# A change to a kernel

A Trainium2 kernel in raw Bass. Each change is traced through the code before it is run; then its result is given, and at the end why.

## The inputs

The reference program's inputs, by name, type and shape:

~~~text
x: float32 [4, 512, 256]
ctx_1024: float32 [4, 512, 256]
fside_BxSxS2_0: float32 [4, 512, 512]
mask_BxSxS2_ik1: int32 [4, 512, 512]
L0_attn_a_param: float32 [256]
L0_attn_w_in: float32 [8, 32, 32]
L0_attn_w_a: float32 [8, 32, 32]
L0_xattn_in_proj_w: float32 [768, 256]
L0_xattn_in_proj_b: float32 [768]
L0_xattn_out_w: float32 [256, 256]
L0_xattn_out_b: float32 [256]
L0_ffn_W_fc: float32 [1024, 256]
L0_ffn_b_fc: float32 [1024]
L0_ffn_A_fc: float32 [16, 256]
L0_ffn_B_fc: float32 [1024, 16]
L0_ffn_W_proj: float32 [256, 1024]
L0_ffn_b_proj: float32 [256]
L0_ffn_A_proj: float32 [16, 1024]
L0_ffn_B_proj: float32 [256, 16]
L1_attn_in_proj_weight: float32 [768, 256]
L1_attn_in_proj_bias: float32 [768]
L1_attn_out_proj_weight: float32 [256, 256]
L1_attn_out_proj_bias: float32 [256]
L1_xattn_wq_k: float32 [256, 256]
L1_xattn_wq_b: float32 [256]
L1_xattn_wk_k: float32 [256, 256]
L1_xattn_wk_b: float32 [256]
L1_xattn_wv_k: float32 [256, 256]
L1_xattn_wv_b: float32 [256]
L1_xattn_wo_k: float32 [256, 256]
L1_xattn_wo_b: float32 [256]
L1_ffn_g1: float32 [256]
L1_ffn_Wq: float32 [256, 256]
L1_ffn_Wdkv: float32 [256, 128]
L1_ffn_Wuk: float32 [128, 256]
L1_ffn_Wuv: float32 [128, 256]
L1_ffn_Wo: float32 [256, 256]
L1_ffn_g2: float32 [256]
L1_ffn_gate_w: float32 [256, 8]
L1_ffn_w1: float32 [8, 256, 512]
L1_ffn_w2: float32 [8, 512, 256]
~~~

## The kernel

This version passes the check below. Parts that the changes do not touch are left out, as marked.

~~~python
import concourse.bass as bass
from concourse import mybir
from contextlib import ExitStack
F32 = mybir.dt.float32
BF16 = mybir.dt.bfloat16
I32 = mybir.dt.int32
ALU = mybir.AluOpType
ACT = mybir.ActivationFunctionType
AX = mybir.AxisListType
P = 128
NB, S, D = 4, 512, 256
H, HD = 16, 16
NT = S // P
NC = D // P
G, J = 4, 4
F = 1024
NF = F // P
R = 16
LAT = 128
NE, EH = 8, 512
NH = EH // P
BANK = 512
QSCALE = 0.25
LN_EPS, RMS_EPS = 1e-5, 1e-6
LORA_SCALING = 2.0
QMAX = 127.0
ROUND = 1.5 * 2.0 ** 23
NEG = -998244352.0
LOWEST = -3.0e38
RMAX = bass.bass_isa.ReduceOp.max
Q_PARTS = (0, 0, 1, 1, 0, 2)
K_PARTS = (0, 1, 0, 1, 2, 0)
ROWS = len(Q_PARTS) * HD
Q_SLOPE = ROWS
K_SLOPE = ROWS + 3
ALL_ROWS = ROWS + 9
CLAMPED = {h: (0 if h < 7 else 1 if h < 9 else 2, 3 if h % 2 == 0 else 2) for h in range(11)}
CLAMP_AT = {}
# ... lines 39 to 42 left out
CLAMP_COLS = _at
PACK = [
    ("gates", 2 * NC * P), ("a_param", NC),
    ("l0_q", NC * D), ("l0_k", NC * D), ("l0_v", NC * D), ("l0_o", G * D),
    ("l0_qb", NC), ("l0_kb", NC), ("l0_vb", D), ("l0_ob", D),
    ("fc", NC * F), ("fc_b", NF), ("proj", NF * D), ("proj_b", D),
    ("l1_q", NC * D), ("l1_k", NC * D), ("l1_v", NC * D), ("l1_o", G * D),
    ("l1_qb", NC), ("l1_kb", NC), ("l1_vb", D), ("l1_ob", D),
    ("x_q", NC * D), ("x_k", NC * D), ("x_v", NC * D), ("x_o", G * D),
    ("x_qb", NC), ("x_kb", NC), ("x_vb", D), ("x_ob", D),
    ("m_q", NC * D), ("m_lat", NC * LAT), ("m_k", D), ("m_v", D), ("m_o", G * D),
    ("g1", D), ("g2", D), ("router", NC * NE), ("ident", P), ("before", NE * NE),
]
PACK_AT, _at = {}, 0
# ... lines 57 to 59 left out
PACK_COLS = _at
CONST = {"ident": 0, "tri_q": P, "tri_k": 2 * P}
CONST_COLS = 3 * P
WINDOW, ALIBI, MASKED, CAUSAL = range(4)
STEPS = {WINDOW: 1, ALIBI: NT, MASKED: NT, CAUSAL: NT}
KINDS = (WINDOW, ALIBI, MASKED, CAUSAL)
QUADS_BEFORE = {WINDOW: 0, ALIBI: G, MASKED: G * 5, CAUSAL: G * 9}
QUADS = G * 13
def corrections(h, q):
    first, n = CLAMPED.get(h, (NT, 0))
    return [(d, CLAMP_AT[h] + m * (S - first * P) + (d - first) * P) for d in range(first, q + 1) for m in range(n)]
# ... lines 71 to 90 left out
class Events:
    def __init__(self, ctx, nc, name, per_turn, once=0):
        self.sem = ctx.enter_context(nc.semaphore(name))
        self.per_turn, self.once, self.name = per_turn, once, name
    def at(self, turn, count):
        return turn * self.per_turn + (self.once + count)
class Steps:
    def __init__(self, counted):
        self.counted, self.count, self.turn = counted, 0, None
    def one(self):
        self.count += 1
        return 1
    def so_far(self):
        return self.count if self.turn is None else self.counted.at(self.turn, self.count)
    def begin(self, turn):
        assert self.count == self.counted.once, (self.counted.name, "once", self.count)
        self.count, self.turn = 0, turn
    def end(self):
        assert self.count == self.counted.per_turn, (self.counted.name, "per turn", self.count)
VECTOR_ONCE, VECTOR_TURN = 25, 185
ACT_ONCE, ACT_TURN = 3, 1
def decoder(nc, ins, out):
    ctx = ExitStack()
    with ctx:
        def sb(name, shape, dt=F32):
            return ctx.enter_context(nc.sbuf_tensor(name, shape, dt))
        def events(name, per_turn, once=0):
            return Events(ctx, nc, name, per_turn, once)
# ... lines 119 to 130 left out
        side = sb("side", [P, max(CLAMP_COLS // 2, 2 * NT * S + NT * S // 2)])
        w1 = sb("w1", [P, 2, NC, EH])
        w2 = sb("w2", [P, 2, NH, D])
        mx = sb("mx", [P, G, NT, J])
        mr = sb("mr", [P, NT, J])
        mp = sb("mp", [P, G, NT, 3, J], BF16)
        mrow = sb("mrow", [3 * J, S], BF16)
        stats = sb("stats", [P, NT, 6])
        mv = sb("mv", [P, NT, 2])
        ve = sb("ve", [P, NT])
        rstd = sb("rstd", [P, NT])
        half = sb("half", [P, NT])
        small = sb("small", [P, 24])
        logit = sb("logit", [P, 4, NT * NE])
        spare = sb("spare", [P, 88])
        comb = sb("comb", [P, NT, NE])
        gat = sb("gat", [P, 3, NT])
        ps = ctx.enter_context(nc.psum_tensor("ps", [P, 8 * BANK], F32))
        def bank(b, n=1):
            return ps[:, b * BANK:(b + n) * BANK]
        def w(name):
            at, n = PACK_AT[name]
            return pack[:, at:at + n]
        def w3(name, a):
            return w(name).rearrange("p (a n) -> p a n", a=a)
        def part(at, *dims):
            n = 1
            for d in dims:
                n *= d
            v = big[:, at:at + n]
            if len(dims) == 2:
                return v.rearrange("p (a b) -> p a b", a=dims[0])
            return v.rearrange("p (a b c) -> p a b c", a=dims[0], b=dims[1])
        tg = part(0, 2, NC, S)
        dec = part(2048, NC, S)
        stp = part(3072, NC, S)
        gx = part(4096, NC, S)
        st = part(5120, NC, S)
        qk = part(0, 2, NC, S)
        parts = big[:, 2048:2048 + 3072].bitcast(BF16).rearrange(
            "p (o i c s) -> p o i c s", o=2, i=3, c=NC)
        hid = part(0, NF, S)
        prob = part(0, 4, J, S)
        rank = big[:, 7168:7168 + 2 * NT * NE * NE].rearrange("p (a n) -> p a n", a=2)
        qtmp = big[:, 0:2048]
        lora = big[0:R, 2048:2048 + 2 * (D + F)]
        clamp = side[:, 0:CLAMP_COLS // 2].bitcast(BF16)
        grp = side[:, 0:NT * S].rearrange("p (a s) -> p a s", a=NT)
        neg = side[:, NT * S:2 * NT * S].rearrange("p (a s) -> p a s", a=NT)
        negt = side[:, 2 * NT * S:2 * NT * S + NT * S // 2].bitcast(BF16).rearrange(
            "p (a s) -> p a s", a=NT)
        rinv = xt[:, 0, :]
        base = ct[:, :, :].rearrange("p c (t d) -> p (c t) d", d=D)
        recip = y[:, 2:4, :].rearrange("p a n -> p (a n)")
        identf = w("ident")
        identb = const[:, CONST["ident"]:CONST["ident"] + P]
        tri_q = const[:, CONST["tri_q"]:CONST["tri_q"] + P]
        tri_k = const[:, CONST["tri_k"]:CONST["tri_k"] + P]
        s_w = events("weights_loaded", 0, 16)
        s_c = events("constants_loaded", 0, 16 * 5)
        s_set = events("buffers_set", 0, 4)
        s_amax = events("weight_max", 0, 2)
        s_amaxall = events("weight_max_everywhere", 0, 2)
        s_lora = events("lora_product", 0, 4)
        s_loraused = events("lora_used", 0, 4)
        s_sp = events("softplus_exp", 0, 2)
        s_prep = events("weights_prepared", 0, 1)
        s_x = events("inputs_loaded", 16 * 2)
        s_alibi = events("alibi_loaded", 16 * 2)
        s_side = events("group_and_mask_loaded", 16 * 3)
        s_vec = events("vector_steps", VECTOR_TURN, VECTOR_ONCE)
        s_act = events("scalar_steps", ACT_TURN, ACT_ONCE)
        s_gates = events("gates_ready", 1)
        s_decay = events("decay_ready", 1)
        s_sq = events("decay_squared", 1)
        s_mult = events("step_ready", 1)
        s_rg = events("recurrence_done", 1)
        s_z = events("output_tile_ready", 6 * NT)
        s_var = events("variance_ready", 8)
        s_rstd = events("rstd_ready", 8)
        s_norm = events("normalised_tile", 8 * NT)
        s_xtp = events("transposed", 6)
        s_xt = events("feature_major_ready", 6)
        s_bias = events("residual_plus_bias", 4)
        s_proj = events("projection_ready", 12)
        s_lat = events("latent_ready", 1)
        s_latc = events("latent_copied", 1)
        s_f = events("q_or_k_float", 2 * 4)
        s_p = [events(f"part_{i}_ready", 2 * 4) for i in range(3)]
        s_negt = events("mask_turned", 1)
        s_sum = events("latent_attention_added", 1)
        s_op = events("operands_loaded", 16 * 12 * 4)
        s_va = events("values_ready", 4)
        s_s = events("scores_ready", J * QUADS)
        s_max = events("maximum_taken", J * QUADS)
        s_mp = events("maximum_split", 4 * G)
        s_mt = events("maximum_transposed", 4 * G)
        s_mc = events("maximum_copied", 4 * G)
        s_md = events("maximum_in_operand", 16 * 4 * G)
        s_t = events("key_major_ready", 2 * QUADS)
        s_exp = events("exp_done", 2 * QUADS)
        s_pg = events("grouped_ready", G * NT)
        s_pv = events("values_summed", QUADS)
        s_o = events("heads_normalised", 4 * G)
        s_h = events("hidden_ready", NF + NE * NH)
        s_hc = events("hidden_done", NF + NE * NH)
        s_router = events("router_ready", 1)
        s_dif = events("router_shifted", 1)
        s_rexp = events("router_exp", 1)
        s_e = events("expert_tile", NE * NT)
        s_ec = events("expert_added", NE * NT)
        s_w1 = events("expert_loaded", 16 * 2 * NE)
        s_ss = events("squares_summed", 2)
        s_out = events("stored", 16)
        def quad(kind, g, s):
            return QUADS_BEFORE[kind] + g * STEPS[kind] + s
        block = ctx.enter_context(nc.Block())
        @block.sync
        def _(sp):
            sp.dma_start(pack[:, :], ins["pack"]).then_inc(s_w.sem, 16)
            sp.dma_start(lora, ins["lora"]).then_inc(s_c.sem, 16)
            sp.dma_start(const[:, :], ins["const"]).then_inc(s_c.sem, 16)
            sp.dma_start(ks[ROWS:ALL_ROWS, :, :], ins["k_rows"]).then_inc(s_c.sem, 16)
            sp.dma_start(qs[K_SLOPE:K_SLOPE + 3, :, :], ins["one_rows"]).then_inc(s_c.sem, 16)
            sp.dma_start(half[:, :], ins["half"]).then_inc(s_c.sem, 16)
            with sp.Fori(0, NB) as turn:
                def expert(e):
                    sp.dma_start(w1[:, e % 2, :, :], ins["w1"][e]).then_inc(s_w1.sem, 16)
                    sp.dma_start(w2[:, e % 2, :, :], ins["w2"][e]).then_inc(s_w1.sem, 16)
                def one(name):
                    return ins[name][bass.ds(turn, 1)].rearrange("a p n m -> (a p) n m")
                x_in, c_in = one("x"), one("c")
                sp.dma_start(xt[:, :, :], x_in).then_inc(s_x.sem, 16)
                sp.dma_start(ct[:, :, :], c_in).then_inc(s_x.sem, 16)
                sp.dma_start(clamp, ins["clamp"]).then_inc(s_alibi.sem, 16)
                expert(0)
                expert(1)
                for a, kind in enumerate(KINDS):
                    if kind == ALIBI:
                        sp.wait_ge(s_pv.sem, s_pv.at(turn, QUADS_BEFORE[ALIBI]))
                        sp.dma_start(qs[Q_SLOPE:Q_SLOPE + 3, :, :], ins["q_rows"]).then_inc(s_alibi.sem, 16)
                    if kind == MASKED:
                        sp.wait_ge(s_pv.sem, s_pv.at(turn, QUADS_BEFORE[MASKED]))
                        g_in, m_in, mt_in = one("group"), one("mask"), one("mask_t")
                        sp.dma_start(neg.bitcast(I32), m_in).then_inc(s_side.sem, 16)
                        sp.dma_start(grp.bitcast(I32), mt_in).then_inc(s_side.sem, 16)
                        sp.wait_ge(s_negt.sem, s_negt.at(turn, 1))
                        sp.dma_start(grp, g_in).then_inc(s_side.sem, 16)
                    for o, dst, slots in ((0, qs, Q_PARTS), (1, ks, K_PARTS)):
                        for i in range(3):
                            sp.wait_ge(s_p[i].sem, s_p[i].at(turn, 2 * a + o + 1))
                            for slot in range(6):
                                if slots[slot] == i:
                                    sp.dma_start(dst[slot * HD:(slot + 1) * HD, :, :], parts[:, o, i, :, :])\
                                      .then_inc(s_op.sem, 16)
                    at = Q_SLOPE + 6 if kind == ALIBI else ROWS
                    for g in range(G):
                        sp.wait_ge(s_mc.sem, s_mc.at(turn, G * a + g + 1))
                        sp.dma_start(qs[at:at + 3, J * g:J * g + J, :], mrow[:, :]).then_inc(s_md.sem, 16)
                for e in range(2, NE):
                    sp.wait_ge(s_e.sem, s_e.at(turn, NT * (e - 1)))
                    expert(e)
                o_out = out[bass.ds(turn, 1)].rearrange("a p n m -> (a p) n m")
                sp.wait_ge(s_norm.sem, s_norm.at(turn, 8 * NT))
                sp.dma_start(o_out, x[:, :, :]).then_inc(s_out.sem, 16)
                stored = sp.snap(s_out.at(turn, 16))
                sp.wait_ge(s_w.sem, 16)
                sp.wait_ge(s_out.sem, stored)
        @block.tensor
        def _(pe):
            def product(dst, lhs_rhs):
                for i, (lhs, rhs) in enumerate(lhs_rhs):
                    ins_ = pe.matmul(dst, lhs, rhs, start=(i == 0), stop=(i == len(lhs_rhs) - 1))
                return ins_
            pe.wait_ge(s_c.sem, 16 * 5)
            pe.wait_ge(s_w.sem, 16)
            a_fc, b_fc = lora[:, 0:D], lora[:, D:D + F]
            a_pr, b_pr = lora[:, D + F:D + 2 * F], lora[:, D + 2 * F:2 * D + 2 * F]
            for c in range(NC):
                for n in range(F // BANK):
                    i = pe.matmul(bank(2 * c + n), a_fc[:, c * P:(c + 1) * P], b_fc[:, n * BANK:(n + 1) * BANK],
                                  start=True, stop=True)
            i.then_inc(s_lora.sem, 1)
            for f in range(NF):
                i = pe.matmul(ps[:, 4 * BANK + f * D:4 * BANK + (f + 1) * D], a_pr[:, f * P:(f + 1) * P], b_pr,
                              start=True, stop=True)
            i.then_inc(s_lora.sem, 1)
            pe.wait_ge(s_prep.sem, 1)
            with pe.Fori(0, NB) as turn:
                gates = w("gates").rearrange("p (g c n) -> p g c n", g=2, c=NC)
                pe.wait_ge(s_x.sem, s_x.at(turn, 16 * 2))
                for g in range(2):
                    for c in range(NC):
                        i = pe.matmul(bank(2 * g + c), gates[:, g, c, :], xt[:, c, :], start=True, stop=True)
                i.then_inc(s_gates.sem, 1)
                pe.wait_ge(s_rg.sem, s_rg.at(turn, 1))
                for t in range(NT):
                    for c in range(NC):
                        i = pe.transpose(ps[:, 4 * BANK + t * D + c * P:4 * BANK + t * D + (c + 1) * P],
                                         xt[:, c, t * P:(t + 1) * P], identf)
                    i.then_inc(s_z.sem, 1)
                def to_feature_major(n, norm, src):
                    for t in range(NT):
                        pe.wait_ge(s_norm.sem, s_norm.at(turn, NT * norm + t + 1))
                        for c in range(NC):
                            i = pe.transpose(ps[:, (6 + c) * BANK + t * P:(6 + c) * BANK + (t + 1) * P],
                                             src[:, t, c * P:(c + 1) * P], identf)
                    i.then_inc(s_xtp.sem, 1)
                    pe.wait_ge(s_xt.sem, s_xt.at(turn, n + 1))
                def project(a, q, k, v, q_src, kv_src, nk=NC):
                    for c in range(NC):
                        i = product(bank(c), [(q[:, n, c * P:(c + 1) * P], q_src[:, n, :]) for n in range(NC)])
                    i.then_inc(s_proj.sem, 1)
                    for c in range(NC):
                        i = product(bank(2 + c), [(k[:, n, c * P:(c + 1) * P], kv_src[:, n, :]) for n in range(nk)])
                    i.then_inc(s_proj.sem, 1)
                    for t in range(NT):
                        i = product(ps[:, 4 * BANK + t * D:4 * BANK + (t + 1) * D],
                                    [(kv_src[:, n, t * P:(t + 1) * P], v[:, n, :]) for n in range(nk)])
                    i.then_inc(s_proj.sem, 1)
                def attend(a, kind):
                    rows = ALL_ROWS - 3 if kind == ALIBI else ROWS
                    pe.wait_ge(s_op.sem, s_op.at(turn, 16 * 12 * (a + 1)))
                    pe.wait_ge(s_va.sem, s_va.at(turn, a + 1))
                    if kind == ALIBI:
                        pe.wait_ge(s_alibi.sem, s_alibi.at(turn, 32))
                    score, key = J * QUADS_BEFORE[kind], 2 * QUADS_BEFORE[kind]
                    for what, g, s in steps_of(kind):
                        heads = range(J * g, J * g + J)
                        if what == "S":
                            for h in heads:
                                if score >= 2:
                                    pe.wait_ge(s_max.sem, s_max.at(turn, score - 1))
                                dst = bank(score % 2)
                                if kind == WINDOW:
                                    for q in range(NT):
                                        t = slice(q * P, (q + 1) * P)
                                        i = pe.matmul(dst[:, t], qs[0:rows, h, t], ks[0:rows, h, t], start=True, stop=True)
                                elif kind == CAUSAL:
                                    t = slice(s * P, (s + 1) * P)
                                    pe.matmul(dst[:, 0:(s + 1) * P], qs[0:rows, h, t], ks[0:rows, h, 0:(s + 1) * P],
                                              start=True, stop=False)
                                    i = pe.matmul(dst[:, t], identb, tri_q, start=False, stop=True)
                                else:
                                    t = slice(s * P, (s + 1) * P)
                                    fix = corrections(h, s) if kind == ALIBI else []
                                    i = pe.matmul(dst, qs[0:rows, h, t], ks[0:rows, h, :], start=True, stop=not fix)
                                    for m, (d, col) in enumerate(fix):
                                        i = pe.matmul(dst[:, (s - d) * P:(s - d + 1) * P], clamp[:, col:col + P], identb,
                                                      start=False, stop=(m == len(fix) - 1))
                                i.then_inc(s_s.sem, 1)
                                score += 1
                        elif what == "M":
                            pe.wait_ge(s_mp.sem, s_mp.at(turn, G * a + g + 1))
                            if g > 0:
                                pe.wait_ge(s_mc.sem, s_mc.at(turn, G * a + g))
                            rows_out = bank(2).bitcast(BF16)
                            for q in range(NT):
                                i = pe.transpose(rows_out[0:3 * J, q * P:(q + 1) * P],
                                                 mp[:, g, q, :, :].rearrange("p i j -> p (i j)"), identb)
                            i.then_inc(s_mt.sem, 1)
                        elif what == "T":
                            pe.wait_ge(s_md.sem, s_md.at(turn, 16 * (G * a + g + 1)))
                            for n in range(J):
                                h = J * g + n
                                if n % 2 == 0 and key >= 2:
                                    pe.wait_ge(s_exp.sem, s_exp.at(turn, key - 1))
                                dst = bank(4 + 2 * (key % 2) + n % 2)
                                if kind == WINDOW:
                                    for q in range(NT):
                                        t = slice(q * P, (q + 1) * P)
                                        i = pe.matmul(dst[:, t], ks[0:rows + 3, h, t], qs[0:rows + 3, h, t], start=True, stop=True)
                                else:
                                    t = slice(s * P, (s + 1) * P)
                                    lo = s * P if kind == CAUSAL else 0
                                    d, np_ = CLAMPED.get(h, (NT, 0)) if kind == ALIBI else (NT, 0)
                                    fixed = [(d, p) for p in range(np_) if d + s < NT]
                                    if kind == MASKED:
                                        pe.matmul(dst, identb, negt[:, s, :], start=True, stop=False)
                                    i = pe.matmul(dst[:, lo:S], ks[0:rows + 3, h, t], qs[0:rows + 3, h, lo:S],
                                                  start=(kind != MASKED), stop=(kind != CAUSAL and not fixed))
                                    if kind == CAUSAL:
                                        i = pe.matmul(dst[:, t], identb, tri_k, start=False, stop=True)
                                    for m, (d, p) in enumerate(fixed):
                                        width = S - d * P
                                        col = CLAMP_AT[h] + p * width
                                        i = pe.matmul(dst[:, (d + s) * P:S], identb, clamp[:, col:col + S - (d + s) * P],
                                                      start=False, stop=(m == len(fixed) - 1))
                                if n % 2 == 1:
                                    i.then_inc(s_t.sem, 1)
                                    key += 1
                        else:
                            q_ = quad(kind, g, s)
                            pe.wait_ge(s_exp.sem, s_exp.at(turn, 2 * (q_ + 1)))
                            if kind == MASKED:
                                pe.wait_ge(s_pg.sem, s_pg.at(turn, NT * g + s + 1))
                            if s == 0 and (a or g):
                                pe.wait_ge(s_o.sem, s_o.at(turn, G * a + g))
                            slot = q_ % 2 if kind == MASKED else q_ % 3
                            first, last = s == 0, s == STEPS[kind] - 1
                            if kind == WINDOW:
                                for q in range(NT):
                                    t = slice(q * P, (q + 1) * P)
                                    for n in range(J):
                                        i = pe.matmul(bank(3)[32 * n:32 * n + 32, t], va[:, q, J * g + n, :],
                                                      prob[:, slot, n, t], start=True, stop=True, tile_position=(0, 32 * n))
                            elif kind == MASKED:
                                for n in range(J):
                                    pe.matmul(bank(3)[32 * n:32 * n + 32, :], ones[:, :], prob[:, slot, n, :],
                                              start=first, stop=False, tile_position=(0, 32 * n), skip_group_check=True)
                                for n in range(J):
                                    i = pe.matmul(bank(3)[32 * n:32 * n + 16, :], va[:, s, J * g + n, 0:HD],
                                                  prob[:, 2 + slot, n, :], start=False, stop=last,
                                                  tile_position=(0, 32 * n), skip_group_check=True)
                            else:
                                lo = s * P if kind == CAUSAL else 0
                                for n in range(J):
                                    i = pe.matmul(bank(3)[32 * n:32 * n + 32, lo:S], va[:, s, J * g + n, :],
                                                  prob[:, slot, n, lo:S], start=first, stop=last, tile_position=(0, 32 * n))
                            i.then_inc(s_pv.sem, 1)
                def project_out(a, wo):
                    pe.wait_ge(s_o.sem, s_o.at(turn, G * (a + 1)))
                    for t in range(NT):
                        i = product(ps[:, 4 * BANK + t * D:4 * BANK + (t + 1) * D],
                                    [(ot[:, g, t * P:(t + 1) * P], wo[:, g, :]) for g in range(G)])
                        i.then_inc(s_z.sem, 1)
                to_feature_major(0, 0, x)
                project(0, w3("l0_q", NC), w3("l0_k", NC), w3("l0_v", NC), xt, ct)
                attend(0, WINDOW)
                project_out(0, w3("l0_o", G))
                to_feature_major(1, 1, x)
                fc, proj = w3("fc", NC), w3("proj", NF)
                for m in range(NF):
                    if m >= 4:
                        pe.wait_ge(s_hc.sem, s_hc.at(turn, m - 3))
                    i = product(bank(m % 4), [(fc[:, n, m * P:(m + 1) * P], xt[:, n, :]) for n in range(NC)])
                    i.then_inc(s_h.sem, 1)
                pe.wait_ge(s_hc.sem, s_hc.at(turn, NF))
                for t in range(NT):
                    i = product(ps[:, 4 * BANK + t * D:4 * BANK + (t + 1) * D],
                                [(hid[:, m, t * P:(t + 1) * P], proj[:, m, :]) for m in range(NF)])
                    i.then_inc(s_z.sem, 1)
                to_feature_major(2, 2, x)
                project(1, w3("l1_q", NC), w3("l1_k", NC), w3("l1_v", NC), xt, xt)
                attend(1, ALIBI)
                project_out(1, w3("l1_o", G))
                to_feature_major(3, 3, x)
                project(2, w3("x_q", NC), w3("x_k", NC), w3("x_v", NC), xt, ct)
                pe.wait_ge(s_negt.sem, s_negt.at(turn, 1))
                attend(2, MASKED)
                project_out(2, w3("x_o", G))
                to_feature_major(4, 5, y)
                product(bank(6), [(w3("m_lat", NC)[:, n, :], xt[:, n, :]) for n in range(NC)]).then_inc(s_lat.sem, 1)
                pe.wait_ge(s_latc.sem, s_latc.at(turn, 1))
                lat = ct[:, 0:1, :]
                project(3, w3("m_q", NC), w3("m_k", 1), w3("m_v", 1), xt, lat, nk=1)
                attend(3, CAUSAL)
                project_out(3, w3("m_o", G))
                to_feature_major(5, 6, y)
                router = w3("router", NC)
                for t in range(NT):
                    i = product(bank(6)[:, t * NE:(t + 1) * NE], [(xt[:, n, t * P:(t + 1) * P], router[:, n, :]) for n in range(NC)])
                i.then_inc(s_router.sem, 1)
                def up(e):
                    pe.wait_ge(s_w1.sem, s_w1.at(turn, 32 * (e + 1)))
                    for m in range(NH):
                        pe.wait_ge(s_hc.sem, s_hc.at(turn, NF + NH * e + m - 3))
                        i = product(bank(m), [(w1[:, e % 2, n, m * P:(m + 1) * P], xt[:, n, :]) for n in range(NC)])
                        i.then_inc(s_h.sem, 1)
                def down(e):
                    pe.wait_ge(s_hc.sem, s_hc.at(turn, NF + NH * (e + 1)))
                    if e == 1:
                        pe.wait_ge(s_dif.sem, s_dif.at(turn, 1))
                    for t in range(NT):
                        if e >= 2:
                            pe.wait_ge(s_ec.sem, s_ec.at(turn, NT * (e - 2) + 2 * (t // 2) + 2))
                        b = (4 if e % 2 == 0 else 6) * BANK
                        i = product(ps[:, b + t * D:b + (t + 1) * D],
                                    [(hid[:, NH * (e % 2) + m, t * P:(t + 1) * P], w2[:, e % 2, m, :]) for m in range(NH)])
                        i.then_inc(s_e.sem, 1)
                up(0)
                for e in range(NE):
                    if e + 1 < NE:
                        up(e + 1)
                    down(e)
        @block.scalar
        def _(act):
            step = Steps(s_act)
            act.wait_ge(s_sp.sem, 1)
            act.activation(small[:, 2:4], small[:, 0:2], ACT.Exp, scale=-1.0).then_inc(s_act.sem, step.one())
            act.wait_ge(s_act.sem, step.so_far())
            act.activation(small[:, 4:6], small[:, 2:4], ACT.Copy, bias=1.0).then_inc(s_act.sem, step.one())
            act.wait_ge(s_act.sem, step.so_far())
            act.activation(small[:, 6:8], small[:, 4:6], ACT.Ln).then_inc(s_act.sem, step.one())
            act.wait_ge(s_prep.sem, 1)
            with act.Fori(0, NB) as turn:
                step.begin(turn)
                act.wait_ge(s_gates.sem, s_gates.at(turn, 1))
                act.activation(tg.rearrange("p g c s -> p (g c s)"), bank(0, 4), ACT.Tanh, scale=0.5).then_inc(s_act.sem, step.one())
                act.wait_ge(s_act.sem, step.so_far())
                for c in range(NC):
                    i = act.activation(dec[:, c, :], tg[:, 1, c, :], ACT.Exp, bias=small[:, 12 + c:13 + c],
                                       scale=small[:, 12 + c:13 + c])
                i.then_inc(s_decay.sem, 1)
                act.wait_ge(s_sq.sem, s_sq.at(turn, 1))
                for c in range(NC):
                    i = act.activation(stp[:, c, :], stp[:, c, :], ACT.Sqrt, bias=small[:, 14:15], scale=-0.25)
                i.then_inc(s_mult.sem, 1)
                def copy_xt(n):
                    act.wait_ge(s_xtp.sem, s_xtp.at(turn, n + 1))
                    act.activation(xt[:, :, :].rearrange("p c s -> p (c s)"), bank(6, 2), ACT.Copy).then_inc(s_xt.sem, 1)
                def squares():
                    for t in range(NT):
                        i = act.activation(big[:, 6144 + t * D:6144 + (t + 1) * D], x[:, t, :], ACT.Square, accum_out=ve[:, t:t + 1])
                    return i
                def split(a, qb, kb):
                    for o, (b, scale) in enumerate(((qb, QSCALE), (kb, 1.0))):
                        act.wait_ge(s_proj.sem, s_proj.at(turn, 3 * a + o + 1))
                        for c in range(NC):
                            bias = b[:, c:c + 1] if b is not None else 0.0
                            i = act.activation(parts[:, o, 0, c, :], bank(2 * o + c), ACT.Identity, bias=bias, scale=scale)
                        i.then_inc(s_p[0].sem, 1)
                        for c in range(NC):
                            bias = b[:, c:c + 1] if b is not None else 0.0
                            i = act.activation(qk[:, o, c, :], bank(2 * o + c), ACT.Identity, bias=bias, scale=scale)
                        i.then_inc(s_f.sem, 1)
                def attend(a, kind):
                    key = 2 * QUADS_BEFORE[kind]
                    for what, g, s in steps_of(kind):
                        if what == "M":
                            act.wait_ge(s_mt.sem, s_mt.at(turn, G * a + g + 1))
                            if a or g:
                                act.wait_ge(s_md.sem, s_md.at(turn, 16 * (G * a + g)))
                            act.activation(mrow[:, :], bank(2)[0:3 * J, :].bitcast(BF16)[:, 0:S], ACT.Copy)\
                               .then_inc(s_mc.sem, 1)
                        elif what == "T":
                            q_ = quad(kind, g, s)
                            ring = 2 if kind == MASKED else 3
                            slot = q_ % ring
                            if q_ - ring >= QUADS_BEFORE[kind]:
                                act.wait_ge(s_pv.sem, s_pv.at(turn, q_ - ring + 1))
                            lo = s * P if kind == CAUSAL else 0
                            for pair in range(2):
                                act.wait_ge(s_t.sem, s_t.at(turn, key + 1))
                                src = bank(4 + 2 * (key % 2), 2).rearrange("p (j s) -> p j s", j=2)
                                act.activation(prob[:, slot, 2 * pair:2 * pair + 2, lo:S], src[:, :, lo:S], ACT.Exp)\
                                   .then_inc(s_exp.sem, 1)
                                key += 1
                copy_xt(0)
                split(0, small[:, 8:10], w("l0_kb"))
                attend(0, WINDOW)
                copy_xt(1)
                for m in range(NF):
                    act.wait_ge(s_h.sem, s_h.at(turn, m + 1))
                    act.activation(hid[:, m, :], bank(m % 4), ACT.Gelu, bias=w("fc_b")[:, m:m + 1]).then_inc(s_hc.sem, 1)
                copy_xt(2)
                split(1, small[:, 10:12], w("l1_kb"))
                attend(1, ALIBI)
                copy_xt(3)
                split(2, small[:, 16:18], w("x_kb"))
                attend(2, MASKED)
                act.wait_ge(s_norm.sem, s_norm.at(turn, 5 * NT))
                squares().then_inc(s_ss.sem, 1)
                copy_xt(4)
                act.wait_ge(s_lat.sem, s_lat.at(turn, 1))
                act.activation(ct[:, 0, :], bank(6), ACT.Copy).then_inc(s_latc.sem, 1)
                split(3, None, None)
                attend(3, CAUSAL)
                act.wait_ge(s_sum.sem, s_sum.at(turn, 1))
                squares().then_inc(s_ss.sem, 1)
                copy_xt(5)
                act.wait_ge(s_dif.sem, s_dif.at(turn, 1))
                act.activation(logit[:, 2, :], logit[:, 1, :], ACT.Exp).then_inc(s_rexp.sem, 1)
                for e in range(NE):
                    for m in range(NH):
                        if m == 0 and e >= 2:
                            act.wait_ge(s_e.sem, s_e.at(turn, NT * (e - 1)))
                        act.wait_ge(s_h.sem, s_h.at(turn, NF + NH * e + m + 1))
                        act.activation(hid[:, NH * (e % 2) + m, :], bank(m), ACT.Silu).then_inc(s_hc.sem, 1)
                step.end()
        @block.gpsimd
# ... lines 612 to 622 left out
                def inverse_root(n):
                    pool.wait_ge(s_var.sem, s_var.at(turn, n + 1))
                    pool.tensor_tensor(rstd[:, :], ve[:, :], half[:, :], ALU.pow).then_inc(s_rstd.sem, 1)
                def add_bias(n, name):
                    pool.wait_ge(s_xtp.sem, s_xtp.at(turn, n + 1))
                    pool.tensor_tensor(x[:, :, :], x[:, :, :], w(name).rearrange("p (a n) -> p a n", a=1)
                                       .to_broadcast([P, NT, D]), ALU.add).then_inc(s_bias.sem, 1)
# ... lines 630 to 635 left out
        def _(dve):
# ... lines 637 to 683 left out
            with dve.Fori(0, NB) as turn:
                step.begin(turn)
                carried = []
                def carry():
                    dve.memset(spare[:, len(carried):len(carried) + 1], 0.0)
                    carried.append(0)
                def z(t):
                    return ps[:, 4 * BANK + t * D:4 * BANK + (t + 1) * D]
# ... lines 692 to 717 left out
                def layer_norm(n, zi):
                    for t in range(NT):
                        if t % 2 == 0:
                            dve.wait_ge(s_z.sem, s_z.at(turn, NT * zi + t + 2))
                        if zi and t == 0:
                            dve.wait_ge(s_bias.sem, s_bias.at(turn, zi))
                        if zi:
                            dve.tensor_tensor(y[:, t, :], z(t), x[:, t, :], ALU.add).then_inc(s_vec.sem, step.one())
                    if zi:
                        dve.wait_ge(s_vec.sem, step.so_far())
                    moments(n, (lambda t: y[:, t, :]) if zi else z)
                def rms_norm(n, k, gain):
                    dve.wait_ge(s_ss.sem, s_ss.at(turn, k + 1))
                    dve.tensor_scalar(ve[:, :], ve[:, :], 1.0 / D, RMS_EPS, ALU.mult, ALU.add).then_inc(s_var.sem, 1)
                    dve.wait_ge(s_rstd.sem, s_rstd.at(turn, n + 1))
                    for t in range(NT):
                        dve.scalar_tensor_tensor(y[:, t, :], x[:, t, :], rstd[:, t:t + 1], w(gain), ALU.mult, ALU.mult)\
                           .then_inc(s_norm.sem, 1)
# ... lines 736 to 833 left out
                dve.wait_ge(s_router.sem, s_router.at(turn, 1))
                dve.tensor_copy(lg, bank(6)[:, 0:NT * NE]).then_inc(s_vec.sem, step.one())
                dve.wait_ge(s_vec.sem, step.so_far())
                dve.tensor_reduce(gat[:, 0, :], lg.rearrange(te, t=NT), AX.X, ALU.max).then_inc(s_vec.sem, step.one())
                l3 = lg.rearrange(te, t=NT)
                dve.wait_ge(s_vec.sem, step.so_far())
                for t in range(NT):
                    i = dve.tensor_scalar(ld[:, t * NE:(t + 1) * NE], lg[:, t * NE:(t + 1) * NE], gat[:, 0, t:t + 1], None,
                                          ALU.subtract)
                i.then_inc(s_dif.sem, 1)
                for t in range(NT):
                    other = l3[:, t:t + 1, :].to_broadcast([P, NE, NE])
                    own = l3[:, t, :].rearrange("p (e a) -> p e a", a=1).to_broadcast([P, NE, NE])
                    for i, op in enumerate((ALU.is_gt, ALU.is_equal)):
                        dve.tensor_tensor(rank[:, i, t * NE * NE:(t + 1) * NE * NE].rearrange("p (e f) -> p e f", e=NE),
                                                    other, own, op).then_inc(s_vec.sem, step.one())
                dve.wait_ge(s_vec.sem, step.so_far())
                for t in range(NT):
                    r1 = rank[:, 1, t * NE * NE:(t + 1) * NE * NE]
                    dve.tensor_tensor(r1, r1, w("before"), ALU.mult).then_inc(s_vec.sem, step.one())
                dve.wait_ge(s_vec.sem, step.so_far())
                dve.tensor_tensor(rank[:, 0, :], rank[:, 0, :], rank[:, 1, :], ALU.add).then_inc(s_vec.sem, step.one())
                dve.wait_ge(s_vec.sem, step.so_far())
                dve.tensor_reduce(lr, rank[:, 0, :].rearrange("p (a f) -> p a f", f=NE), AX.X, ALU.add).then_inc(s_vec.sem, step.one())
                dve.wait_ge(s_vec.sem, step.so_far())
                dve.wait_ge(s_rexp.sem, s_rexp.at(turn, 1))
# ... lines 860 to 865 left out
                for t in range(NT):
                    dve.tensor_scalar(comb[:, t, :], lr[:, t * NE:(t + 1) * NE], gat[:, 2, t:t + 1], None, ALU.mult).then_inc(s_vec.sem, step.one())
                dve.wait_ge(s_vec.sem, step.so_far())
                for e in range(NE):
                    for t in range(NT):
                        if t % 2 == 0:
                            dve.wait_ge(s_e.sem, s_e.at(turn, NT * e + t + 2))
                        if e > 0:
                            dve.wait_ge(s_ec.sem, s_ec.at(turn, NT * (e - 1) + t + 1))
                        b = (4 if e % 2 == 0 else 6) * BANK
                        dve.scalar_tensor_tensor(y[:, t, :], ps[:, b + t * D:b + (t + 1) * D], comb[:, t, e:e + 1],
                                                 base[:, t, :] if e == 0 else y[:, t, :], ALU.mult, ALU.add)\
                           .then_inc(s_ec.sem, 1)
                dve.wait_ge(s_ec.sem, s_ec.at(turn, NE * NT))
                moments(7, lambda t: y[:, t, :])
                step.end()
def by_heads(np, v):
    a = v.reshape(v.shape[:-1] + (H // NC, NC, HD))
    return np.ascontiguousarray(np.moveaxis(a, (-3, -2, -1), (-1, -3, -2))).reshape(v.shape)
def lay_out(np, i):
    def rows(m):
        return np.ascontiguousarray(m.reshape(m.shape[0] // P, P, -1).transpose(1, 0, 2)).reshape(P, -1)
    def padded(m):
        out = np.zeros((G, J, 32, D), np.float32)
        out[:, :, 0:HD] = m.reshape(G, J, HD, D)
        return np.ascontiguousarray(out.reshape(G, P, D).transpose(1, 0, 2)).reshape(P, G * D)
    def column(v):
        return np.ascontiguousarray(v.reshape(-1, P).T)
    def everywhere(v):
        return np.broadcast_to(v.reshape(1, -1), (P, v.size))
    def diagonal(m):
        out = np.zeros((NC, P, P), np.float32)
        for h in range(8):
            c, at = h // 4, 32 * (h % 4)
            out[c, at:at + 32, at:at + 32] = m[h]
        return np.ascontiguousarray(out.transpose(1, 0, 2)).reshape(P, NC * P)
    w0, b0 = i["L0_xattn_in_proj_w"], i["L0_xattn_in_proj_b"]
    w1, b1 = i["L1_attn_in_proj_weight"], i["L1_attn_in_proj_bias"]
    p = {
        "gates": np.concatenate([diagonal(i["L0_attn_w_in"]), diagonal(i["L0_attn_w_a"])], 1),
# ... lines 906 to 911 left out
        "router": rows(i["L1_ffn_gate_w"]), "ident": np.eye(P, dtype=np.float32),
        "before": everywhere(np.tril(np.ones((NE, NE), np.float32), -1)),
    }
    for name, wq, wk, wv, wo, bq, bk, bv, bo in (
        ("l0", w0[:D].T, w0[D:2 * D].T, w0[2 * D:].T, i["L0_xattn_out_w"].T,
         b0[:D], b0[D:2 * D], b0[2 * D:], i["L0_xattn_out_b"]),
        ("l1", w1[:D].T, w1[D:2 * D].T, w1[2 * D:].T, i["L1_attn_out_proj_weight"].T,
         b1[:D], b1[D:2 * D], b1[2 * D:], i["L1_attn_out_proj_bias"]),
        ("x", i["L1_xattn_wq_k"], i["L1_xattn_wk_k"], i["L1_xattn_wv_k"], i["L1_xattn_wo_k"],
# ... lines 921 to 926 left out
    def tiles(a):
        return np.ascontiguousarray(a.reshape(NB, a.shape[1] // P, P, a.shape[2]).transpose(0, 2, 1, 3))
    return {
# ... lines 930 to 933 left out
        "mask": tiles(i["mask_BxSxS2_ik1"]), "mask_t": tiles(i["mask_BxSxS2_ik1"].transpose(0, 2, 1)),
        "w1": np.ascontiguousarray(i["L1_ffn_w1"].reshape(NE, NC, P, EH).transpose(0, 2, 1, 3)),
        "w2": np.ascontiguousarray(i["L1_ffn_w2"].reshape(NE, NH, P, D).transpose(0, 2, 1, 3)),
    } | constants(np)
def constants(np):
    bf16 = mybir.dt.np(BF16)
    def in_parts(v):
        out = []
        for _ in range(3):
            out.append(v.astype(bf16))
            v = (v - out[-1].astype(np.float32)).astype(np.float32)
        return out
# ... lines 946 to 960 left out
def kernel(**inputs):
# ... lines 962 to 966 left out
    ins = {name: nc.dram_tensor(f"in_{name}", a.shape, mybir.dt.from_np(a.dtype), kind="ExternalInput").ap()
           for name, a in arrays.items()}
    out = nc.dram_tensor("out", (NB, P, NT, D), F32, kind="ExternalOutput").ap()
    decoder(nc, ins, out)
    result = run_bass_kernel_spmd(nc, [{f"in_{name}": a for name, a in arrays.items()}], core_ids=[0])
    tokens = result.results[0]["out"]
    return np.ascontiguousarray(tokens.transpose(0, 2, 1, 3)).reshape(NB, S, D)
~~~

## The check

Each version is built for the chip and then run in the instruction-level simulator with its race detector on. The run must end, and the outputs must be finite and agree with the reference within bounds. A version can fail by a data race, a semaphore race, a deadlock, NaN or inf, wrong values, a read of memory that it has not written, or a refusal by the build. The simulator fills memory that was never written with NaN and refuses most reads of bytes that still belong to an earlier tile.

## Change 1, to the kernel above

~~~diff
--- before.py
+++ after.py
@@ -239,7 +239,8 @@
         s_rexp = events("router_exp", 1)
         s_e = events("expert_tile", NE * NT)
         s_ec = events("expert_added", NE * NT)
-        s_w1 = events("expert_loaded", 16 * 2 * NE)
+        s_w1 = [events(f"expert_up_{i}_loaded", 16 * NE // 2) for i in range(2)]
+        s_w2 = [events(f"expert_down_{i}_loaded", 16 * NE // 2) for i in range(2)]
         s_ss = events("squares_summed", 2)
         s_out = events("stored", 16)
         def quad(kind, g, s):
@@ -254,17 +255,23 @@
             sp.dma_start(qs[K_SLOPE:K_SLOPE + 3, :, :], ins["one_rows"]).then_inc(s_c.sem, 16)
             sp.dma_start(half[:, :], ins["half"]).then_inc(s_c.sem, 16)
             with sp.Fori(0, NB) as turn:
-                def expert(e):
-                    sp.dma_start(w1[:, e % 2, :, :], ins["w1"][e]).then_inc(s_w1.sem, 16)
-                    sp.dma_start(w2[:, e % 2, :, :], ins["w2"][e]).then_inc(s_w1.sem, 16)
+                def expert_up(e):
+                    if e >= 2:
+                        sp.wait_ge(s_h.sem, s_h.at(turn, NF + NH * (e - 1)))
+                    sp.dma_start(w1[:, e % 2, :, :], ins["w1"][e]).then_inc(s_w1[e % 2].sem, 16)
+                def expert_down(e):
+                    if e >= 2:
+                        sp.wait_ge(s_e.sem, s_e.at(turn, NT * (e - 1)))
+                    sp.dma_start(w2[:, e % 2, :, :], ins["w2"][e]).then_inc(s_w2[e % 2].sem, 16)
                 def one(name):
                     return ins[name][bass.ds(turn, 1)].rearrange("a p n m -> (a p) n m")
                 x_in, c_in = one("x"), one("c")
                 sp.dma_start(xt[:, :, :], x_in).then_inc(s_x.sem, 16)
                 sp.dma_start(ct[:, :, :], c_in).then_inc(s_x.sem, 16)
                 sp.dma_start(clamp, ins["clamp"]).then_inc(s_alibi.sem, 16)
-                expert(0)
-                expert(1)
+                for e in range(2):
+                    expert_up(e)
+                    expert_down(e)
                 for a, kind in enumerate(KINDS):
                     if kind == ALIBI:
                         sp.wait_ge(s_pv.sem, s_pv.at(turn, QUADS_BEFORE[ALIBI]))
@@ -288,8 +295,8 @@
                         sp.wait_ge(s_mc.sem, s_mc.at(turn, G * a + g + 1))
                         sp.dma_start(qs[at:at + 3, J * g:J * g + J, :], mrow[:, :]).then_inc(s_md.sem, 16)
                 for e in range(2, NE):
-                    sp.wait_ge(s_e.sem, s_e.at(turn, NT * (e - 1)))
-                    expert(e)
+                    expert_up(e)
+                    expert_down(e)
                 o_out = out[bass.ds(turn, 1)].rearrange("a p n m -> (a p) n m")
                 sp.wait_ge(s_norm.sem, s_norm.at(turn, 8 * NT))
                 sp.dma_start(o_out, x[:, :, :]).then_inc(s_out.sem, 16)
@@ -492,12 +499,13 @@
                     i = product(bank(6)[:, t * NE:(t + 1) * NE], [(xt[:, n, t * P:(t + 1) * P], router[:, n, :]) for n in range(NC)])
                 i.then_inc(s_router.sem, 1)
                 def up(e):
-                    pe.wait_ge(s_w1.sem, s_w1.at(turn, 32 * (e + 1)))
+                    pe.wait_ge(s_w1[e % 2].sem, s_w1[e % 2].at(turn, 16 * (e // 2 + 1)))
                     for m in range(NH):
                         pe.wait_ge(s_hc.sem, s_hc.at(turn, NF + NH * e + m - 3))
                         i = product(bank(m), [(w1[:, e % 2, n, m * P:(m + 1) * P], xt[:, n, :]) for n in range(NC)])
                         i.then_inc(s_h.sem, 1)
                 def down(e):
+                    pe.wait_ge(s_w2[e % 2].sem, s_w2[e % 2].at(turn, 16 * (e // 2 + 1)))
                     pe.wait_ge(s_hc.sem, s_hc.at(turn, NF + NH * (e + 1)))
                     if e == 1:
                         pe.wait_ge(s_dif.sem, s_dif.at(turn, 1))
~~~

### Trace

1. Hunks in order.
   - Semaphores: `s_w1` changes from one `Events` (per turn 16·2·8 = 256) to a list of two (per turn 16·8//2 = 64). A new list `s_w2` has the same shape.
   - Sync, definitions: `expert(e)` splits into `expert_up` (buffer `w1`, slot e % 2, waits on `s_h`) and `expert_down` (buffer `w2`, slot e % 2, waits on `s_e`).
   - Sync, start of turn: experts 0 and 1 are loaded by the two halves, in the same order as before.
   - Sync, tail: the wait ahead of the pair moves into the halves.
   - Tensor: `up` waits on `s_w1[e % 2]`, and `down` gains a wait on `s_w2[e % 2]`. No shape, PSUM bank or operand changes.

2. Names and counts. The printed declarations make 58 semaphores, counting three for `s_p`. Replacing one by four gives 61, and the Trainium skill's overview gives 256 per core. The four semaphore names differ. The printed users of `s_w1` are the sync and tensor blocks, and both are converted to the indexed form. Parts of the gpsimd and vector blocks are left out, but every use of the expert weights that is printed is on the tensor engine.
   Per turn, slot 0 takes experts 0, 2, 4, 6 and slot 1 takes 1, 3, 5, 7. Each list member therefore gets four DMAs of 16, which is 64, as declared.

3. Wait values in `up`. `pe.wait_ge(s_w1[e % 2].sem, s_w1[e % 2].at(turn, 16 * (e // 2 + 1)))`, with `once` = 0.
   - Turn 0: e=0 waits 16 on list entry 0; e=1 waits 16 on entry 1; e=2 waits 32 on entry 0; e=7 waits 64 on entry 1.
   - Turn 1: e=0 waits 64+16 = 80. Turn 3: e=7 waits 192+64 = 256.
   Each value is the total after exactly the load of that expert into that slot, so the arithmetic holds across turns.

4. Does `down` still wait for its `w2` before reading it? The old wait of 32·(e+1) in `up` covered both buffers. The new wait at the head of `down(e)` uses 16·(e//2+1) on `s_w2[e % 2]`. For e=0 this is 16, for e=3 it is 32, for e=7 it is 64. It comes before the matmuls with `w2[:, e % 2, m, :]`, and `up` reads no `w2`. The first read is covered.

5. Is `w1` overwritten too early? `expert_up(e)` for e ≥ 2 waits `s_h.at(turn, NF + NH * (e - 1))`, with NF = 8 and NH = 4.
   - e=2 waits 12. `s_h` gets 8 from the dense hidden layer, then 4 from `up(0)`, so 12 is met by the last product of `up(0)`, the only reader of slot 0 so far.
   - e=5 waits 24 = 8+16, the end of `up(3)`, slot 1.
   - e=7 waits 32 = 8+24, the end of `up(5)`, slot 1.
   Could the count be reached while a matmul still reads `w1`? The increment is on `i`, the instruction returned by `product`, its last matmul. The Trainium skill's TensorE page says matmuls start and end in program order, and its PSUM page says engine-attached updates fire on completion. The fourth increment of `up(0)` thus follows all eight of its matmuls. The LDWEIGHTS of a matmul that has completed has necessarily read its weights, so pulling LDWEIGHTS ahead does not harm this side.

6. The other side of pull-ahead: could a weight load for `up(2)` read slot 0 before the new data lands? `w1` is the stationary operand there. The wait of 32 on entry 0 stands ahead of the products in the instruction stream, and every later product of `up(2)` follows it. Nothing in the diff moves a load ahead of its wait.

7. Is `w2` overwritten too early? `expert_down(e)` waits `s_e.at(turn, NT * (e - 1))`: e=2 waits 4 (all of `down(0)`), e=5 waits 16 (through `down(3)`), e=7 waits 24 (through `down(5)`). Each token tile's last matmul carries one `s_e` increment, so the reads of slot e % 2 have ended.

8. Can a wait be met by parts of two DMAs? The DMA page of the Trainium skill warns that two DMAs in flight on one semaphore can fill each other's count. `s_w1[0]`: the load of expert 2 is issued after `s_h` ≥ 12, which needs `up(0)`, which itself waited for 16. So expert 0's load has fully arrived before expert 2's starts. The same chain holds for 4 after 2, 6 after 4, and for entry 1. For `s_w2[0]`: the load of 2 follows `down(0)`, which waited for its 16. One load at most is in flight per semaphore. The same chain orders write after write in a slot.

9. Turn boundary. Turn 1's `expert_up(0)` has no wait of its own and writes slot 0, last read by `up(6)`. Sync has by then executed `sp.wait_ge(s_norm.sem, s_norm.at(turn, 8 * NT))`. The final normalised tiles follow `dve.wait_ge(s_ec.sem, s_ec.at(turn, NE * NT))`, which needs `s_e` 32, i.e. all of `down(7)`. `moments` is left out, but the vector engine passes that wait before calling it. `up(6)` and both last weight waits precede `down(7)` in the tensor stream, so reads are over and all 64 increments of every list entry were consumed or preceded. For `s_w2[0]`, expert 6's load was awaited by `down(6)`.

10. Deadlock. Tensor order: up0, up1, down0, up2, down1, up3, down2, … up7, down6, down7. Sync order: U2 (needs up0), D2 (needs down0), U3 (needs up1), D3 (needs down1), U4 (needs up2), D4 (needs down2).
    - up2 needs U2, which needs up0: earlier.
    - up3 needs U3, which sits behind D2, needing down0: earlier than up3.
    - up4 needs U4, behind D3, needing down1; down1 comes before up3 in the tensor stream.
    - up7 needs U7, behind D6, needing down4, which comes before up6.
    Always an earlier event, so no cycle. Before the tail, sync's last attention wait is `s_mc` for kind 3, which the scalar engine produces without expert weights.

11. Did the old wait hold anything else back? It delayed `w1` of expert e until `s_e` = 4(e−1), so `up(e)` could not begin before `down(e-2)` ended. `down(e-2)` precedes `up(e)` on the tensor queue anyway. Banks 0–3 remain guarded by `s_hc`, `hid` by the scalar engine's `s_e` wait, banks 4–7 by `s_ec` and `s_dif`, all untouched.

12. Engine legality: sync gains waits on `s_h` with a turn-dependent value, the same form as its `s_e` waits. The extra 40·turn expression is one more register value; the printed lines give no limit for it.

13. Weighing. No fault was met. The riskiest new access is the early refill of `w1`, closed by `s_h.at(turn, NF + NH * (e - 1))` together with the in-order increments on the last matmul of each product. The split wait for `w2` is closed by the new first line of `down`. The forecast is that the version passes, the small remainder being builder behaviour on the added waits.

Verdict before the run: it passes the check (chance of passing: 95 in 100).

### Result

The version passed the check.

## Why change 1 passed

A near version failed with a semaphore race:

~~~text
SemaphoreRace: SP (I-264) increments semaphore 155:expert_up_loaded from 48 to 64 and is not ordered after PE (I-3362)'s wait for it >= 48, which can be met by SP (I-254) (incremented it to 48) and also by this update: on hardware the wait may pass after either.
~~~

From that version to this one:

~~~diff
--- before.py
+++ after.py
@@ -240,6 +240,6 @@
         s_e = events("expert_tile", NE * NT)
         s_ec = events("expert_added", NE * NT)
-        s_w1 = events("expert_up_loaded", 16 * NE)
-        s_w2 = events("expert_down_loaded", 16 * NE)
+        s_w1 = [events(f"expert_up_{i}_loaded", 16 * NE // 2) for i in range(2)]
+        s_w2 = [events(f"expert_down_{i}_loaded", 16 * NE // 2) for i in range(2)]
         s_ss = events("squares_summed", 2)
         s_out = events("stored", 16)
@@ -259,9 +259,9 @@
                     if e >= 2:
                         sp.wait_ge(s_h.sem, s_h.at(turn, NF + NH * (e - 1)))
-                    sp.dma_start(w1[:, e % 2, :, :], ins["w1"][e]).then_inc(s_w1.sem, 16)
+                    sp.dma_start(w1[:, e % 2, :, :], ins["w1"][e]).then_inc(s_w1[e % 2].sem, 16)
                 def expert_down(e):
                     if e >= 2:
                         sp.wait_ge(s_e.sem, s_e.at(turn, NT * (e - 1)))
-                    sp.dma_start(w2[:, e % 2, :, :], ins["w2"][e]).then_inc(s_w2.sem, 16)
+                    sp.dma_start(w2[:, e % 2, :, :], ins["w2"][e]).then_inc(s_w2[e % 2].sem, 16)
                 def one(name):
                     return ins[name][bass.ds(turn, 1)].rearrange("a p n m -> (a p) n m")
@@ -500,5 +500,5 @@
                 i.then_inc(s_router.sem, 1)
                 def up(e):
-                    pe.wait_ge(s_w1.sem, s_w1.at(turn, 16 * (e + 1)))
+                    pe.wait_ge(s_w1[e % 2].sem, s_w1[e % 2].at(turn, 16 * (e // 2 + 1)))
                     for m in range(NH):
                         pe.wait_ge(s_hc.sem, s_hc.at(turn, NF + NH * e + m - 3))
@@ -506,5 +506,5 @@
                         i.then_inc(s_h.sem, 1)
                 def down(e):
-                    pe.wait_ge(s_w2.sem, s_w2.at(turn, 16 * (e + 1)))
+                    pe.wait_ge(s_w2[e % 2].sem, s_w2[e % 2].at(turn, 16 * (e // 2 + 1)))
                     pe.wait_ge(s_hc.sem, s_hc.at(turn, NF + NH * (e + 1)))
                     if e == 1:
~~~

The easiest place to break is the early refill of `w1`: it now waits on `s_h` instead of `s_e`, so a load can be issued while the tensor engine has not yet passed its wait for the expert before it.

The near version kept one `s_w1`. Its message names PE's wait for >= 48, which is `16 * (e + 1)` for e=2, and the increment from 48 to 64, which is the load of e=3. That load waits for `s_h` at 8+4·2 = 16, the end of `up(1)`, and stands on sync behind expert 2's `w2` load, which waits for `s_e` 4, the end of `down(0)`. `up(2)`, which holds the wait, comes later than both, so nothing puts the increment after the wait, and no wait on sync puts it after the increment to 48 that the wait counted. The rule is the message's: an increment that could also meet a wait must be ordered after it, or after the increments that the wait counted.

Here `s_w1[e % 2]` separates the slots. After expert 2, entry 0 is next raised by expert 4, gated on `s_h` 8+4·3 = 20, the end of `up(2)`, whose head waits for 32 on that entry. For `w2` the same split holds: `down(2)` waits for 32 before the `s_e` 12 that releases expert 4. The near version's `s_w2` likely had the same fault; not reported.

In the kernel before the change a single `s_w1` was safe there because expert 3's loads waited for `s_e` 8, after `down(1)`, which follows `up(2)`.

On a chip. No chip run of this version is shown, and a pass in the simulator leaves that open.

The trace in hindsight. The forecast was right. Step 8 decided it: each load on an entry is issued only after the tensor engine passed the wait for the previous one, the ordering the near version lacked. Steps 5 and 7 give the gates and step 9 the turn boundary; their counts (12, 24, 32 and 4, 16, 24) recount. Step 9 partly rested on the left-out `moments`, and step 12 on the builder accepting the added `s_h` wait on sync; the pass settles both for this check.

To carry over. When a refill is released earlier, or a shared load semaphore is split, check for each load that its increment is ordered after every wait on that semaphore which it could also meet, or after the increments that such a wait counted; counts that add up are not enough.
